# A change to a kernel

A Trainium2 kernel in raw Bass. Each change is traced through the code before it is run; then its result is given, and at the end why.

## The inputs

From the reference program:

~~~python
kernel_name = 'mk_xattn_ffn_d2_seqx_r4_6cc0a0'
~~~

The reference program's inputs, by name, type and shape:

~~~text
x: float32 [4, 512, 256]
ctx_768: float32 [4, 1024, 192]
L0_xattn_w_q: float32 [256, 1024]
L0_xattn_w_k: float32 [192, 1024]
L0_xattn_w_v: float32 [192, 1024]
L0_xattn_w_o: float32 [1024, 256]
L0_xattn_b_o: float32 [256]
L0_ffn_gate_weight: float32 [32, 256]
L0_ffn_e_score_correction_bias: float32 [32]
L0_ffn_experts_gate_up: float32 [32, 256, 256]
L0_ffn_experts_down: float32 [32, 256, 128]
L0_ffn_shared_gate_w: float32 [256, 256]
L0_ffn_shared_up_w: float32 [256, 256]
L0_ffn_shared_down_w: float32 [256, 256]
L1_xattn_Wq: float32 [256, 1024]
L1_xattn_Wk: float32 [192, 1024]
L1_xattn_Wv: float32 [192, 1024]
L1_xattn_Wo: float32 [1024, 256]
L1_xattn_bo: float32 [256]
L1_ffn_up: float32 [8, 512, 256]
L1_ffn_gate: float32 [8, 512, 256]
L1_ffn_down: float32 [8, 256, 512]
L1_ffn_router: float32 [8, 256]
L1_ffn_w_up_s: float32 [512, 256]
L1_ffn_w_gate_s: float32 [512, 256]
L1_ffn_w_down_s: float32 [256, 512]
~~~

## The kernel

This version passes the check below. Parts that the changes do not touch are left out, as marked.

~~~python
import concourse.bass as bass
from concourse import mybir
from contextlib import ExitStack
F32 = mybir.dt.float32
F32R = mybir.dt.float32r
I32 = mybir.dt.int32
ALU = mybir.AluOpType
ACT = mybir.ActivationFunctionType
AX = mybir.AxisListType
ds = bass.ds
P = 128
BATCH, SEQ, DIM = 4, 512, 256
SKV, CTXD = 1024, 192
HEADS, DH = 16, 64
TOK = BATCH * SEQ
NT = TOK // P
KD = DIM // P
HP = HEADS // 2
QT = SEQ // P
# ... lines 20 to 22 left out
BANK = 512
BLK = TOK // BANK
# ... lines 25 to 32 left out
SORTED = LAYERS[1]
TILES = NT + SORTED["experts"] - 1
HID = SORTED["per"] * P
ECOL = 2 * KD * HID + SORTED["per"] * DIM
def build(nc, x, ctx_top, ctx_bot, layer_in, out):
    stack = ExitStack()
    def scope():
        return ExitStack()
    with stack:
        def sb(where, name, shape, dt=F32):
            return where.enter_context(nc.sbuf_tensor(name, shape, dt))
        def sems(where, prefix, names):
            return {n: where.enter_context(nc.semaphore(f"{prefix}_{n}")) for n in names.split()}
        ident = sb(stack, "ident", [P, P])
        ones = sb(stack, "ones", [P, DH])
        xnT_hi = sb(stack, "xnT_hi", [P, KD, TOK], F32R)
        xnT_lo = sb(stack, "xnT_lo", [P, KD, TOK], F32R)
        xres = sb(stack, "xres", [P, NT, DIM])
        ctx_scope = stack.enter_context(scope())
        ctx_hi = sb(ctx_scope, "ctx_hi", [P, BATCH * SKV], F32R)
        ctx_lo = sb(ctx_scope, "ctx_lo", [P, BATCH * SKV], F32R)
        ctx_hl = sb(ctx_scope, "ctx_hl", [P, BATCH * SKV], F32R)
        sorted_x = nc.dram_tensor("sorted_x", (TILES * P, DIM), F32, kind="Internal").ap()
        sorted_y = nc.dram_tensor("sorted_y", (TILES * P, DIM), F32, kind="Internal").ap()
        psum = stack.enter_context(nc.psum_tensor("psum", [P, 8 * BANK], F32))
        x_tiles = x.rearrange("(t p) d -> p t d", p=P)
# ... lines 59 to 66 stand in the diff
                mean = sb(s, tag + "mean", [P, NT])
# ... lines 68 to 71 left out
                if keep is None:
                    xn, xn_groups = sb(s, tag + "xn", [P, 2, 2, DIM]), 2
# ... lines 74 to 83 stand in the diff
                    def group_bank(g):
                        return bank(g % 2).rearrange("p (k t) -> p k t", k=KD)
                    @block.sync
                    def _(sp):
                        if source is not None:
                            for half in range(2):
# ... lines 90 to 129 stand in the diff
                            pe.wait_ge(sem["id"], 3)
                        for g in range(NG):
                            pe.wait_ge(sem["xn"], g + 1)
                            if g >= 2:
                                pe.wait_ge(sem["lo"], g - 1)
# ... lines 135 to 140 left out
                    def _(dve):
# ... lines 142 to 147 left out
                        def link(ins):
                            nonlocal n
                            n += 1
                            ins.then_inc(sem["batch"], 1)
                            dve.wait_ge(sem["batch"], n)
# ... lines 153 to 176 left out
                        for g in range(NG):
                            if g + 1 < NG:
                                normalise(g + 1)
                            dve.wait_ge(sem["hi"], g + 1)
                            cols = slice(2 * g * P, 2 * (g + 1) * P)
# ... lines 182 to 197 stand in the diff
                w_split = sb(s, tag + "w_split", [P, 2, WCOL], F32R)
# ... lines 199 to 205 left out
                probs = sb(s, tag + "probs", [P, 2, KVT, SEQ])
# ... lines 207 to 213 stand in the diff
                    O, TOTAL = bank(4), bank(5)
                    PIECES = ["K0", "K1", "V0", "Q", "V1", "V2", "V3"]
                    RING = dict(K0=7, K1=6, V0=7, Q=6, V1=7, V2=6, V3=7, OUT0=6, OUT1=7, MT=6)
# ... lines 217 to 231 left out
                    def run(eng, segment):
                        segment(0, 0, first=True)
                        with eng.Fori(0, HP - 1) as hp:
                            for b in range(1, BATCH + 1):
                                segment(hp, b)
                        for b in range(1, BATCH):
                            segment(HP - 1, b, ahead=b < BATCH - 1)
# ... lines 239 to 241 left out
                        sp.dma_start(bias_sb, bias.partition_broadcast(P)).then_inc(sem["bias"], 16)
                        sp.dma_start(wo_sb[:, :], wo[0, :, :]).then_inc(sem["wo"], 16)
                        with sp.Fori(0, HP - 1) as hp:
                            sp.wait_ge(sem["wlo"], hp + 1)
# ... lines 246 to 251 left out
                    def _(pool):
# ... lines 253 to 258 left out
                        pool.wait_ge(sem["bias"], 16)
                        for t in range(NT):
                            nc.gpsimd.tensor_tensor(xres[:, t, :], xres[:, t, :], bias_sb, ALU.add).then_inc(sem["biased"], 1)
                        def accumulate(hp, b):
                            i = hp * BATCH
                            n = 0
                            for kv in range(1, KVT):
                                for h in range(2):
                                    pool.wait_ge(sem["exp"], i * 8 + (8 * b + 2 * (kv // 2) + h + 1))
                                    if kv > 1:
                                        pool.wait_ge(sem["acc"], i * (2 * KVT - 2) + ((2 * KVT - 2) * b + n - 1))
# ... lines 270 to 278 stand in the diff
                            act.wait_ge(sem["raw"], hp * 16 + 16)
                            nc.scalar.activation(w_hi, raw[:, :], ACT.Copy).then_inc(sem["whi"], 1)
                        def evacuate(piece, hp, b):
                            i, par = hp * BATCH, b % 2
                            src = bank(RING[piece])
# ... lines 284 to 295 left out
                            last.then_inc(sem["hi"], 1)
                        def max_rows(hp, b):
                            i, par = hp * BATCH, b % 2
                            act.wait_ge(sem["mt"], i + (b + 1))
                            for h in range(2):
                                nc.scalar.activation(q_lm[DH:DH + 1, par, h, :], bank(RING["MT"])[32 * h:32 * h + 1, :],
                                                     ACT.Copy, scale=-1.0).then_inc(sem["mrow"], 1)
                        def exps(hp, b, p):
                            i, h, kp = hp * BATCH, p % 2, p // 2
                            act.wait_ge(sem["qk"], i * 8 + (8 * b + p + 1))
# ... lines 306 to 334 stand in the diff
                        def low_parts(piece, hp, b):
                            i, par = hp * BATCH, b % 2
                            src = bank(RING[piece])
                            dve.wait_ge(sem["hi"], i * 3 + (3 * b + LOWS.index(piece) + 1))
# ... lines 339 to 348 left out
                            last.then_inc(sem["lo"], 1)
                        def values(piece, hp, b):
                            i, par, n = hp * BATCH, b % 2, VALUES.index(piece)
                            dst = v[:, par, 2 * n:2 * n + 2, :]
                            dve.wait_ge(sem["vh"], i * NV + (NV * b + n + 1))
                            nc.vector.tensor_tensor(dst, halves(piece)[:, :, 1, :], dst, ALU.add).then_inc(sem["v"], 1)
# ... lines 355 to 359 left out
                        def invert(hp, b):
                            i = hp * BATCH
                            dve.wait_ge(sem["total"], i + (b + 1))
                            nc.vector.reciprocal(inv[:, :], TOTAL).then_inc(sem["inv"], 1)
                        def normalise(hp, b):
                            i = hp * BATCH
# ... lines 366 to 380 stand in the diff
                            if not first:
                                invert(hp, b - 1)
                            for piece in PIECES:
                                if ahead:
                                    leave(piece, hp, b + 1)
                                if piece == "Q" and not first:
                                    normalise(hp, b - 1)
                            if b == BATCH - 2 and not isinstance(hp, int):
                                split_weights(hp + 1)
# ... lines 390 to 397 stand in the diff
                        for t in range(8):
                            maximum(0, 0, t)
# ... lines 400 to 407 stand in the diff
# ... lines 408 to 410 left out
                        def project(piece, hp, b, first=False):
                            i, batch = hp * BATCH, b % BATCH
                            dst = bank(RING[piece])
                            if piece in ("K0", "K1"):
                                if piece == "K0":
                                    if batch == 0:
                                        pe.wait_ge(sem["wlo"], hp + (b // BATCH + 1))
# ... lines 418 to 424 stand in the diff
                                last = split_product(dst, [(w_hi[:, WK[0]], ctx_hi[:, cols]), (w_hi[:, WK[0]], ctx_lo[:, cols]),
                                                           (w_lo[:, WK[0]], ctx_hi[:, cols]), (w_hi[:, WK[1]], ctx_hl[:, cols]),
                                                           (w_lo[:, WK[1]], ctx_hl[:, cols])])
                            elif piece == "Q":
                                pe.wait_ge(sem["lo"], i * 3 + (3 * b + 2))
                                rows = slice(batch * SEQ, (batch + 1) * SEQ)
# ... lines 431 to 437 left out
                                    pe.wait_ge(sem["lo"], i * 3 + (3 * b + 1))
                                elif piece == "V2":
                                    pe.wait_ge(sem["lo"], i * 3 + (3 * b + 3))
# ... lines 441 to 453 left out
                                pe.wait_ge(sem["lo"], i * 3 + (3 * b + 3))
# ... lines 455 to 484 left out
                        def pv(hp, b, kv):
                            i, par = hp * BATCH, b % 2
                            if kv == 0:
                                pe.wait_ge(sem["norm"], i + (b + 1))
# ... lines 489 to 495 left out
                                last.then_inc(sem["pv"], 1)
                        def total(hp, b):
                            i = hp * BATCH
                            pe.wait_ge(sem["acc"], i * (2 * KVT - 2) + (2 * KVT - 2) * (b + 1))
                            pe.wait_ge(sem["inv"], i + (b + 1))
                            for h in range(2):
                                last = nc.tensor.matmul(TOTAL[HEAD[h], :], ones[:, :], psums[:, h, :], start=True, stop=True)
                            last.then_inc(sem["total"], 1)
                        def output(hp, b, half, ahead=True):
                            i = hp * BATCH
                            if half == 0:
                                pe.wait_ge(sem["norm"], i + (b + 2))
                                pe.wait_ge(sem["wo"], (hp + b // BATCH) * 16 + 16)
                                if ahead:
                                    pe.wait_ge(sem["v"], i * NV + (NV * (b + 3) - 1))
                            elif ahead:
                                pe.wait_ge(sem["v"], i * NV + NV * (b + 3))
                            for n in range(2):
                                t = 2 * half + n
                                last = nc.tensor.matmul(bank(RING[f"OUT{half}"])[:, n * DIM:(n + 1) * DIM],
                                                        o_sb[:, t * P:(t + 1) * P], wo_sb[:, :], start=True, stop=True)
                            last.then_inc(sem["out"], 1)
                        def segment(hp, b, first=False, ahead=True):
                            for what in ORDER:
                                if isinstance(what, int):
                                    qk(hp, b, what)
                                elif what in PIECES:
                                    if ahead:
                                        project(what, hp, b + 1)
                                elif not first:
                                    pv(hp, b - 1, int(what[1]))
                            for t in range(8):
                                if ahead:
                                    score(hp, b + 1, t)
                                if not first and t >= 6:
                                    output(hp, b - 1, t - 6, ahead)
                                if t < KVT - LATE:
                                    pv(hp, b, t)
# ... lines 534 to 540 stand in the diff
                            project(piece, 0, 0, first=True)
# ... lines 542 to 545 left out
                        for kv in range(KVT - LATE, KVT):
# ... lines 547 to 559 stand in the diff
                top = sb(s, tag + "top", [P, NT, 8])
# ... lines 561 to 564 left out
                if place is not None:
                    slot_of, expert_of = place
                    earlier = sb(s, tag + "earlier", [P, P])
                    every = sb(s, tag + "every", [P, P])
                    index, slots, tile_expert = (sb(s, tag + n, [P, n_]) for n, n_ in
                                                 (("index", TILES), ("slots", NT), ("tile_expert", TILES)))
# ... lines 571 to 585 stand in the diff
                            nc.gpsimd.affine_select(out=earlier[:, :], in_=every[:, :], compare_op=ALU.is_gt, fill=0.0, base=0,
                                                    pattern=[[1, P]], channel_multiplier=-1).then_inc(sem["const"], 1)
# ... lines 588 to 620 stand in the diff
                            n += 1
                            ins.then_inc(sem["step"], 1)
                            dve.wait_ge(sem["step"], n)
# ... lines 624 to 643 left out
                        def sort_tokens():
                            nc.vector.memset(start[:, :, 0:1], 0.0).then_inc(sem["picked"], 1)
                            link(nc.vector.memset(index[:, :], 1.0))
                            link(nc.vector.tensor_tensor_scan(tile_expert[:, :], index[:, :], index[:, :], 0.0, ALU.mult, ALU.add))
                            link(nc.vector.tensor_scalar(index[:, :], tile_expert[:, :], -1.0, None, ALU.add))
# ... lines 649 to 655 stand in the diff
                            link(nc.vector.tensor_scalar(tiles[:, :], upto[:, :, NT - 1], 1.0 / P, None, ALU.mult))
# ... lines 657 to 666 left out
                            link(nc.vector.tensor_scalar(tiles[:, :], tiles[:, :], float(P), None, ALU.mult))
# ... lines 668 to 674 stand in the diff
                            link(nc.vector.tensor_copy(slot_of[:, :], slots[:, :]))
                        dve.wait_ge(sem["scores"], 1)
                        if G:
                            dve.wait_ge(sem["bias"], 16)
# ... lines 679 to 696 left out
                        first = cfg["shared"] * NT
# ... lines 698 to 700 left out
                        for c in range(per if place is None else 0):
                            link(nc.vector.tensor_copy(
                                weights_of[:, first:].rearrange("p (e c t) -> p c t e", c=per, t=NT)[:, c, :, :], sel[:, :, :]))
        def expert_phase(tag, chunks, packed, weights_of, xres, dispatch=None):
            with scope() as s:
                raw = sb(s, tag + "raw", [P, 2, MCOL])
                w_hi = sb(s, tag + "w_hi", [P, 2, MCOL], F32R)
                w_lo = sb(s, tag + "w_lo", [P, 2, MCOL], F32R)
                act_g = sb(s, tag + "act_g", [P, 2, BANK])
                hid = sb(s, tag + "hid", [P, 2, BANK])
                hid_hi = sb(s, tag + "hid_hi", [P, 4, BANK], F32R)
                hid_lo = sb(s, tag + "hid_lo", [P, 4, BANK], F32R)
                sem = sems(s, tag, "raw0 raw1 whi wlo gu silu mul hhi hlo down fma")
                sent = [s.enter_context(nc.semaphore(f"{tag}sent{n}")) for n in range(NT)] if dispatch else []
                UNITS = chunks * BLK
                ROUND = 2 * BLK
                ROUNDS = UNITS // ROUND
                TB = NT // BLK
                with nc.Block() as block:
                    def run(eng, unit):
                        unit(0, 0)
                        unit(0, 1)
                        with eng.Fori(0, ROUNDS - 1) as j:
                            for u in range(2, ROUND + 2):
                                unit(j, u)
                        for u in range(2, ROUND):
                            unit(ROUNDS - 1, u)
# ... lines 728 to 731 left out
                                sp.wait_ge(sem["wlo"], j * 2 + (par + 1))
# ... lines 733 to 735 left out
                    def _(pool):
                        pool.sem_inc(sem["wlo"], 2)
                        with pool.Fori(0, chunks // 2) as j:
                            for par in range(2):
                                pool.wait_ge(sem["whi"], j * 2 + (par + 1))
                                nc.gpsimd.tensor_tensor(w_lo[:, par, :], raw[:, par, :], w_hi[:, par, :], ALU.subtract)\
                                    .then_inc(sem["wlo"], 1)
                        if dispatch is not None:
                            rows, slot_of = dispatch
# ... lines 745 to 753 left out
                            nc.scalar.activation(w_hi[:, c % 2, :], raw[:, c % 2, :], ACT.Copy).then_inc(sem["whi"], 1)
# ... lines 755 to 758 left out
                                act.wait_ge(sem["down"], k + BLK * c)
                                split(j, c)
                            act.wait_ge(sem["gu"], k + (u + 1))
                            act.wait_ge(sem["mul"], k + (u + 1))
                            nc.scalar.activation(act_g[:, u % 2, :], bank(u % 2), ACT.Silu).then_inc(sem["silu"], 1)
                            act.wait_ge(sem["mul"], k + (u + 3))
                            act.wait_ge(sem["down"], k + (u + 1))
                            nc.scalar.activation(hid_hi[:, u % 4, :], hid[:, u % 2, :], ACT.Copy).then_inc(sem["hhi"], 1)
# ... lines 767 to 770 left out
                        dve.sem_inc(sem["mul"], 2)
                        dve.sem_inc(sem["fma"], 4)
                        def add(j, u):
                            k = j * ROUND
                            dve.wait_ge(sem["down"], k + (u + 5))
                            dve.wait_ge(sem["fma"], k + (u + 1))
# ... lines 777 to 782 left out
                            last.then_inc(sem["fma"], 1)
                        def unit(j, u):
                            k = j * ROUND
                            dve.wait_ge(sem["silu"], k + (u + 1))
                            nc.vector.tensor_tensor(hid[:, u % 2, :], bank(2 + u % 2), act_g[:, u % 2, :], ALU.mult)\
                                .then_inc(sem["mul"], 1)
                            if u >= 2:
                                add(j, u - 2)
                            dve.wait_ge(sem["hhi"], k + (u + 1))
                            nc.vector.tensor_tensor(hid_lo[:, u % 4, :], hid[:, u % 2, :], hid_hi[:, u % 4, :], ALU.subtract)\
                                .then_inc(sem["hlo"], 1)
# ... lines 794 to 798 left out
                        pe.sem_inc(sem["down"], 4)
# ... lines 800 to 803 left out
                                pe.wait_ge(sem["wlo"], j * 2 + (u // BLK + 3))
                            pe.wait_ge(sem["mul"], k + (u + 1))
# ... lines 806 to 813 left out
                            last.then_inc(sem["gu"], 1)
# ... lines 815 to 817 left out
                            pe.wait_ge(sem["hlo"], k + (u + 1))
                            pe.wait_ge(sem["fma"], k + (u + 3))
# ... lines 820 to 824 left out
                            last.then_inc(sem["down"], 1)
# ... lines 826 to 832 left out
        def sorted_phase(tag, weights, loaded, place, rows, xres, store):
# ... lines 834 to 837 left out
            with scope() as s:
# ... lines 839 to 848 left out
                with nc.Block() as block:
                    def there(r, u):
                        return not isinstance(r, int) or 0 <= 2 * r + u < TILES
                    def run(eng, step):
                        for u in (-1, 0, 1, 2):
                            step(0, u)
                        with eng.Fori(0, LOOP) as r:
                            for u in (3, 4):
                                step(r, u)
                        for u in range(3, TILES + 3 - 2 * LOOP):
                            step(LOOP, u)
# ... lines 860 to 894 left out
                                act.wait_ge(sem["gu"], k + (u + 2))
                                nc.scalar.activation(xsT[:, (u + 1) % 2, :], bank(5, KD * P), ACT.Copy).then_inc(sem["xcopy"], 1)
                            if there(r, u):
                                act.wait_ge(sem["gu"], k + (u + 3))
                                act.wait_ge(sem["mul"], k + (u + 1))
                                nc.scalar.activation(gated[:, u % 2, :], bank(u % 2), ACT.Silu).then_inc(sem["silu"], 1)
                            if there(r, u - 1):
                                act.wait_ge(sem["ht"], k + (u + 2))
                                act.wait_ge(sem["down"], k + u)
# ... lines 904 to 910 left out
                        dve.sem_inc(sem["mul"], 2)
# ... lines 912 to 915 left out
                                dve.wait_ge(sem["silu"], k + (u + 1))
                                dve.wait_ge(sem["ht"], k + (u + 1))
                                nc.vector.tensor_tensor(hid[:, u % 2, :], bank(2 + u % 2), gated[:, u % 2, :], ALU.mult)\
                                    .then_inc(sem["mul"], 1)
                            if there(r, u - 2):
                                dve.wait_ge(sem["down"], k + (u + 1))
# ... lines 922 to 928 left out
                    def _(pe):
# ... lines 930 to 935 left out
                        def step(r, u):
# ... lines 937 to 948 left out
                                pe.wait_ge(sem["mul"], k + (u + 1))
# ... lines 950 to 953 left out
                                last.then_inc(sem["gu"], 1)
                            if there(r, u - 1):
                                pe.wait_ge(sem["mul"], k + (u + 2))
# ... lines 957 to 961 left out
                            if there(r, u - 2):
# ... lines 963 to 968 left out
                                last.then_inc(sem["down"], 1)
                        run(pe, step)
        w = layer_in[0]
# ... lines 972 to 978 stand in the diff
            route_phase("L0r_", cfg, w["router"], w["router_bias"], weights_of)
            expert_phase("L0e_", chunks, w["experts"], weights_of, xres)
        w = layer_in[1]
        cfg = LAYERS[1]
        norm_phase("L1i_", xres)
        attention_phase("L1a_", w["attention"], w["out"], w["out_bias"], xres)
        ctx_scope.close()
        with scope() as s:
            weights_of = sb(s, "L1weights_of", [P, cfg["shared"] * NT])
            place = sb(s, "L1slot_of", [P, NT], I32), sb(s, "L1expert_of", [P, TILES], I32)
# ... lines 989 to 997 stand in the diff
# ... lines 998 to 1003 left out
        for hp in range(HP):
# ... lines 1005 to 1010 left out
    def chunk(gate, up, down):
        cols = [m[:, k * P:(k + 1) * P].T for m in (gate, up) for k in range(KD)]
        return np.concatenate(cols + [down.T], axis=1)
    def router(w):
# ... lines 1015 to 1049 left out
~~~

## The check

Each version is built for the chip and then run in the instruction-level simulator with its race detector on. The run must end, and the outputs must be finite and agree with the reference within bounds. A version can fail by a data race, a semaphore race, a deadlock, NaN or inf, wrong values, a read of memory that it has not written, or a refusal by the build. The simulator fills memory that was never written with NaN and refuses most reads of bytes that still belong to an earlier tile.

## Change 1, to the kernel above

~~~diff
--- before.py
+++ after.py
@@ -59,8 +59,9 @@
         out_tiles = out.rearrange("(t p) d -> p t d", p=P)
         def bank(n, width=BANK):
             return psum[:, n * BANK:n * BANK + width]
-        def norm_phase(tag, xres, source=None, keep=None, prefetch=None, clear=()):
+        def norm_phase(tag, xres, source=None, keep=None, wipe=None, clear=()):
             NG = NT // 2
+            STAGES = BATCH
             NCH = 2 * BATCH
             with scope() as s:
                 stats = sb(s, tag + "stats", [P, NT, 6])
@@ -74,10 +75,12 @@
                 else:
                     xn, xn_groups = keep[:, :, :].rearrange("p (g i) d -> p g i d", i=2), NG
                 if source is not None:
-                    stage = sb(s, tag + "stage", [P, 2, SKV])
+                    stage = sb(s, tag + "stage", [P, STAGES, SKV])
+                if wipe is not None:
                     zeros = sb(s, tag + "zeros", [P, DIM])
                 sem = sems(s, tag, "stat batch sqrt xn tr hi lo"
-                           + (" x0 x1 id staged0 staged1 chi clo zero cleared" if source is not None else ""))
+                           + (" x0 x1 id chi clo_top clo_rest " + " ".join(f"staged{n}" for n in range(STAGES)) if source is not None else "")
+                           + (" zero wiped" if wipe is not None else ""))
                 with nc.Block() as block:
                     def chunk(n):
                         return slice((n % BATCH) * SKV, (n % BATCH + 1) * SKV)
@@ -90,40 +93,47 @@
                                 tiles = slice(half * NG, (half + 1) * NG)
                                 sp.dma_start(xres[:, tiles, :], source[:, tiles, :]).then_inc(sem[f"x{half}"], 16)
                             for n in range(NCH):
-                                if n >= 2:
-                                    sp.wait_ge(sem["clo"], n - 1)
+                                if n >= STAGES:
+                                    sp.wait_ge(sem["clo_top"], n - STAGES + 1)
                                 src = ctx_top if n < BATCH else ctx_bot
-                                sp.dma_start(stage[:, n % 2, :], src[:, chunk(n)]).then_inc(sem[f"staged{n % 2}"], 16)
+                                sp.dma_start(stage[:, n % STAGES, :], src[:, chunk(n)]).then_inc(sem[f"staged{n % STAGES}"], 16)
+                        if wipe is not None:
                             sp.wait_ge(sem["zero"], 1)
-                            sp.dma_start(sorted_x.rearrange("(t p) d -> p t d", p=P),
-                                         zeros[:, :].unsqueeze(1).broadcast_to([P, TILES, DIM])).then_inc(sem["cleared"], 16)
-                            sp.wait_ge(sem["cleared"], 16)
+                            sp.dma_start(wipe.rearrange("(t p) d -> p t d", p=P),
+                                         zeros[:, :].unsqueeze(1).broadcast_to([P, wipe.shape[0] // P, DIM])).then_inc(sem["wiped"], 16)
+                            sp.wait_ge(sem["wiped"], 16)
                     @block.gpsimd
                     def _(pool):
                         for used in clear:
                             pool.sem_clear(used)
+                        if wipe is not None:
+                            nc.gpsimd.memset(zeros[:, :], 0.0).then_inc(sem["zero"], 1)
                         if source is not None:
                             nc.gpsimd.memset(ident[:, :], 0.0).then_inc(sem["id"], 1)
                             nc.gpsimd.memset(ones[:, :], 1.0).then_inc(sem["id"], 1)
-                            nc.gpsimd.memset(zeros[:, :], 0.0).then_inc(sem["zero"], 1)
                             pool.wait_ge(sem["id"], 2)
                             nc.gpsimd.affine_select(out=ident[:, :], in_=ident[:, :], compare_op=ALU.not_equal, fill=1.0, base=0,
                                                     pattern=[[-1, P]], channel_multiplier=1).then_inc(sem["id"], 1)
+                            for n in range(BATCH):
+                                pool.wait_ge(sem["chi"], n + 1)
+                                nc.gpsimd.tensor_tensor(ctx_lo[:, chunk(n)], stage[:, n, :], ctx_hi[:, chunk(n)], ALU.subtract)\
+                                    .then_inc(sem["clo_top"], 1)
                     @block.scalar
                     def _(act):
-                        if prefetch is not None:
-                            prefetch(act)
+                        def context(n):
+                            act.wait_ge(sem[f"staged{n % STAGES}"], 16 * (n // STAGES + 1))
+                            dst = ctx_hi if n < BATCH else ctx_hl
+                            nc.scalar.activation(dst[:, chunk(n)], stage[:, n % STAGES, :], ACT.Copy).then_inc(sem["chi"], 1)
+                        for n in range(BATCH if source is not None else 0):
+                            context(n)
                         act.wait_ge(sem["batch"], 8)
                         nc.scalar.activation(std[:, :], var[:, :], ACT.Sqrt).then_inc(sem["sqrt"], 1)
                         for g in range(NG):
                             act.wait_ge(sem["tr"], g + 1)
                             nc.scalar.activation(xnT_hi[:, :, 2 * g * P:2 * (g + 1) * P], group_bank(g), ACT.Copy)\
                                 .then_inc(sem["hi"], 1)
-                        if source is not None:
-                            for n in range(NCH):
-                                act.wait_ge(sem[f"staged{n % 2}"], 16 * (n // 2 + 1))
-                                dst = ctx_hi if n < BATCH else ctx_hl
-                                nc.scalar.activation(dst[:, chunk(n)], stage[:, n % 2, :], ACT.Copy).then_inc(sem["chi"], 1)
+                        for n in range(BATCH, NCH if source is not None else BATCH):
+                            context(n)
                     @block.tensor
                     def _(pe):
                         if source is not None:
@@ -182,16 +192,12 @@
                             nc.vector.tensor_tensor(xnT_lo[:, :, cols], group_bank(g), xnT_hi[:, :, cols], ALU.subtract)\
                                 .then_inc(sem["lo"], 1)
                         if source is not None:
-                            for n in range(NCH):
+                            for n in range(BATCH, NCH):
                                 dve.wait_ge(sem["chi"], n + 1)
-                                if n < BATCH:
-                                    nc.vector.tensor_tensor(ctx_lo[:, chunk(n)], stage[:, n % 2, :], ctx_hi[:, chunk(n)],
-                                                            ALU.subtract).then_inc(sem["clo"], 1)
-                                else:
-                                    nc.vector.tensor_tensor(ctx_hl[DH:P, chunk(n)], stage[DH:P, n % 2, :], ctx_hl[DH:P, chunk(n)],
-                                                            ALU.subtract).then_inc(sem["clo"], 1)
+                                nc.vector.tensor_tensor(ctx_hl[DH:P, chunk(n)], stage[DH:P, n % STAGES, :], ctx_hl[DH:P, chunk(n)],
+                                                        ALU.subtract).then_inc(sem["clo_rest"], 1)
         attention_sems = sems(stack, "a", "raw wo bias biased whi wlo one proj hi lo vh v score max mt mrow qk exp acc "
-                                          "total inv pv norm out added")
+                                          "total inv pv norm out ocopy added")
         def attention_phase(tag, weights, wo, bias, xres):
             with scope() as s:
                 raw = sb(s, tag + "raw", [P, WCOL])
@@ -207,7 +213,8 @@
                 psums = sb(s, tag + "psums", [P, 2, SEQ])
                 row_max = sb(s, tag + "row_max", [P, QT, P])
                 inv = sb(s, tag + "inv", [P, SEQ])
-                o_sb = sb(s, tag + "o_sb", [P, SEQ])
+                o_sb = inv
+                out_sb = sb(s, tag + "out_sb", [P, 2, 2 * DIM])
                 bias_sb = inv[:, 0:DIM]
                 sem = attention_sems
                 with nc.Block() as block:
@@ -270,9 +277,22 @@
                                     a = probs[:, h, 0, :] if kv == 1 else psums[:, h, :]
                                     nc.gpsimd.tensor_tensor(psums[:, h, :], a, probs[:, h, kv, :], ALU.add).then_inc(sem["acc"], 1)
                                     n += 1
-                        with pool.Fori(0, HP) as hp:
-                            for b in range(BATCH):
-                                accumulate(hp, b)
+                        def add_output(hp, b):
+                            o = hp * (2 * BATCH)
+                            for half in range(2):
+                                t = (b % BATCH) * QT + 2 * half
+                                rows = xres[:, t:t + 2, :].rearrange("p t d -> p (t d)")
+                                pool.wait_ge(sem["ocopy"], o + (2 * b + half + 3))
+                                pool.wait_ge(sem["added"], o + (2 * b + half + 3))
+                                nc.gpsimd.tensor_tensor(rows, out_sb[:, half, :], rows, ALU.add).then_inc(sem["added"], 1)
+                        def segment(hp, b, first=False, ahead=True):
+                            accumulate(hp, b)
+                            if not first:
+                                add_output(hp, b - 1)
+                        pool.wait_ge(sem["biased"], NT)
+                        pool.sem_inc(sem["added"], 2 * BATCH + 2)
+                        run(pool, segment)
+                        add_output(HP - 1, BATCH - 1)
                     @block.scalar
                     def _(act):
                         def split_weights(hp):
@@ -306,29 +326,36 @@
                             nc.scalar.activation(probs[:, h, 2 * kp:2 * kp + 2, :],
                                                  slot(p).rearrange("p (n q) -> p n q", n=2), ACT.Exp, scale=SCALE)\
                                 .then_inc(sem["exp"], 1)
+                        def copy_output(hp, b):
+                            o = hp * (2 * BATCH)
+                            for half in range(2):
+                                act.wait_ge(sem["out"], o + (2 * b + half + 1))
+                                act.wait_ge(sem["added"], o + (2 * b + half + 1 + 2 * BATCH))
+                                nc.scalar.activation(out_sb[:, half, :], bank(RING[f"OUT{half}"]), ACT.Copy).then_inc(sem["ocopy"], 1)
                         def segment(hp, b, first=False, ahead=True):
                             for what in ORDER:
                                 if isinstance(what, int):
                                     exps(hp, b, what)
                                 elif ahead and what in PIECES:
                                     evacuate(what, hp, b + 1)
-                            if ahead and b == BATCH - 2:
-                                if isinstance(hp, int):
-                                    return max_rows(hp, b + 1)
+                            if b == BATCH - 2 and not isinstance(hp, int):
                                 act.wait_ge(sem["proj"], hp * (NP * BATCH) + NP * BATCH)
                                 split_weights(hp + 1)
+                            if not first:
+                                copy_output(hp, b - 1)
                             if ahead:
                                 max_rows(hp, b + 1)
+                        act.sem_inc(sem["ocopy"], 2)
                         split_weights(0)
                         for piece in PIECES:
                             evacuate(piece, 0, 0)
                         max_rows(0, 0)
                         run(act, segment)
+                        copy_output(HP - 1, BATCH - 1)
                     @block.vector
                     def _(dve):
                         dve.sem_inc(sem["norm"], 1)
                         dve.sem_inc(sem["inv"], 1)
-                        dve.sem_inc(sem["added"], 2)
                         def split_weights(hp):
                             dve.wait_ge(sem["whi"], hp + 1)
                             nc.vector.tensor_tensor(w_lo, raw[:, :], w_hi, ALU.subtract).then_inc(sem["wlo"], 1)
@@ -366,15 +393,6 @@
                             dve.wait_ge(sem["inv"], i + (b + 2))
                             dve.wait_ge(sem["pv"], i + (b + 1))
                             nc.vector.tensor_tensor(o_sb[:, :], O, inv[:, :], ALU.mult).then_inc(sem["norm"], 1)
-                        def add_output(hp, b, half):
-                            i = hp * BATCH
-                            dve.wait_ge(sem["out"], i * 2 + (2 * b + half + 1))
-                            if b == 0 and half == 0 and isinstance(hp, int) and hp == 0:
-                                dve.wait_ge(sem["biased"], NT)
-                            t = (b % BATCH) * QT + 2 * half
-                            rows = xres[:, t:t + 2, :].rearrange("p t d -> p (t d)")
-                            dve.wait_ge(sem["lo"], i * 3 + (3 * b + 3))
-                            nc.vector.tensor_tensor(rows, bank(RING[f"OUT{half}"]), rows, ALU.add).then_inc(sem["added"], 1)
                         def leave(piece, hp, b):
                             (values if piece in VALUES else low_parts)(piece, hp, b)
                         def segment(hp, b, first=False, ahead=True):
@@ -390,8 +408,6 @@
                             for t in range(8):
                                 if ahead:
                                     maximum(hp, b + 1, t)
-                                if not first and t >= 6:
-                                    add_output(hp, b - 1, t - 6)
                         split_weights(0)
                         for piece in PIECES:
                             leave(piece, 0, 0)
@@ -400,8 +416,6 @@
                         run(dve, segment)
                         invert(HP - 1, BATCH - 1)
                         normalise(HP - 1, BATCH - 1)
-                        for half in range(2):
-                            add_output(HP - 1, BATCH - 1, half)
                     @block.tensor
                     def _(pe):
                         def split_product(dst, terms):
@@ -418,7 +432,7 @@
                                     if not first:
                                         pe.wait_ge(sem["v"], i * NV + NV * b)
                                         if b > 1:
-                                            pe.wait_ge(sem["added"], i * 2 + 2 * (b - 1))
+                                            pe.wait_ge(sem["ocopy"], i * 2 + 2 * (b - 1))
                                 elif not first:
                                     pe.wait_ge(sem["mrow"], i * 2 + 2 * b)
                                 cols = slice(batch * SKV + half_of(piece).start, batch * SKV + half_of(piece).stop)
@@ -534,7 +548,7 @@
                             total(hp, b)
                             if ahead:
                                 if not first:
-                                    pe.wait_ge(sem["added"], hp * (2 * BATCH) + (2 * b + 1))
+                                    pe.wait_ge(sem["ocopy"], hp * (2 * BATCH) + (2 * b + 1))
                                 transpose_max(hp, b + 1)
                         pe.wait_ge(sem["one"], 5)
                         for piece in PIECES:
@@ -547,13 +561,14 @@
                             pv(HP - 1, BATCH - 1, kv)
                         for half in range(2):
                             output(HP - 1, BATCH - 1, half, ahead=False)
-        def route_phase(tag, cfg, router, bias, weights_of, place=None):
+        def route_phase(tag, cfg, router, bias, weights_of, place=None, prefetch=None):
             E, per = cfg["experts"], cfg["per"]
             G = cfg["groups"]
             with scope() as s:
                 rt = sb(s, tag + "rt", [P, KD, E])
-                rt_hi = sb(s, tag + "rt_hi", [P, KD, E], F32R)
-                rt_lo = sb(s, tag + "rt_lo", [P, KD, E], F32R)
+                rt_hi = sb(s, tag + "rt_hi", [P, KD, P], F32R)
+                rt_lo = sb(s, tag + "rt_lo", [P, KD, P], F32R)
+                logits_T = sb(s, tag + "logits_T", [E, BLK, BANK])
                 scores = sb(s, tag + "scores", [P, NT, E])
                 choice = sb(s, tag + "choice", [P, NT, E])
                 eq, gt, sel, start = (sb(s, tag + n, [P, NT, E]) for n in ("eq", "gt", "sel", "start"))
@@ -571,15 +586,19 @@
                     held, upto, over = (sb(s, tag + n, [P, E, NT]) for n in ("held", "upto", "over"))
                     tiles, end = (sb(s, tag + n, [P, E]) for n in ("tiles", "end"))
                     past = sb(s, tag + "past", [P, TILES, E])
-                sem = sems(s, tag, "rt hi lo logits scores step" + (" bias" if G else "") + (" const picked counted" if place else ""))
+                sem = sems(s, tag, "rt pad hi lo logits copied turned scores step" + (" bias" if G else "") + (" const picked counted" if place else ""))
                 with nc.Block() as block:
                     @block.sync
                     def _(sp):
                         sp.dma_start(rt[:, :, :], router).then_inc(sem["rt"], 16)
+                        if prefetch is not None:
+                            prefetch(sp)
                         if G:
                             sp.dma_start(bias_sb[:, :], bias.partition_broadcast(P)).then_inc(sem["bias"], 16)
                     @block.gpsimd
                     def _(pool):
+                        for part in (rt_hi, rt_lo):
+                            nc.gpsimd.memset(part[:, :, :].bitcast(F32), 0.0).then_inc(sem["pad"], 1)
                         if place is not None:
                             nc.gpsimd.memset(every[:, :], 1.0).then_inc(sem["const"], 1)
                             pool.wait_ge(sem["const"], 1)
@@ -588,33 +607,42 @@
                     @block.scalar
                     def _(act):
                         act.wait_ge(sem["rt"], 16)
-                        nc.scalar.activation(rt_hi[:, :, :], rt[:, :, :], ACT.Copy).then_inc(sem["hi"], 1)
-                        act.wait_ge(sem["logits"], 1)
-                        nc.scalar.activation(scores[:, :, :], bank(0, NT * E).rearrange("p (t e) -> p t e", e=E),
+                        act.wait_ge(sem["pad"], 2)
+                        nc.scalar.activation(rt_hi[:, :, 0:E], rt[:, :, :], ACT.Copy).then_inc(sem["hi"], 1)
+                        for blk in range(BLK):
+                            act.wait_ge(sem["logits"], blk + 1)
+                            nc.scalar.activation(logits_T[:, blk, :], bank(blk)[0:E, :], ACT.Copy).then_inc(sem["copied"], 1)
+                        act.wait_ge(sem["turned"], 1)
+                        nc.scalar.activation(scores[:, :, :], bank(BLK, NT * E).rearrange("p (t e) -> p t e", e=E),
                                              ACT.Sigmoid if G else ACT.Copy).then_inc(sem["scores"], 1)
                     @block.tensor
                     def _(pe):
                         pe.wait_ge(sem["lo"], 1)
-                        for t in range(NT):
-                            rows = slice(t * P, (t + 1) * P)
+                        for blk in range(BLK):
+                            rows = slice(blk * BANK, (blk + 1) * BANK)
                             n = 0
                             for k in range(KD):
-                                for a, w in ((xnT_hi, rt_hi), (xnT_lo, rt_hi), (xnT_hi, rt_lo)):
-                                    last = nc.tensor.matmul(bank(0)[:, t * E:(t + 1) * E], a[:, k, rows], w[:, k, :],
-                                                            start=n == 0, stop=n == 3 * KD - 1)
+                                for w, a in ((rt_hi, xnT_hi), (rt_hi, xnT_lo), (rt_lo, xnT_hi)):
+                                    last = nc.tensor.matmul(bank(blk), w[:, k, :], a[:, k, rows], start=n == 0, stop=n == 3 * KD - 1)
                                     n += 1
-                        last.then_inc(sem["logits"], 1)
+                            last.then_inc(sem["logits"], 1)
+                        for t in range(NT):
+                            blk, n = divmod(t, NT // BLK)
+                            pe.wait_ge(sem["copied"], blk + 1)
+                            last = nc.tensor.transpose(bank(BLK)[:, t * E:(t + 1) * E], logits_T[:, blk, n * P:(n + 1) * P],
+                                                       ident[0:E, 0:E])
+                        last.then_inc(sem["turned"], 1)
                         if place is not None:
                             pe.wait_ge(sem["const"], 2)
                             pe.wait_ge(sem["picked"], 1)
                             picked = sel[:, :, :].rearrange("p t e -> p (t e)")
-                            nc.tensor.matmul(bank(1, NT * E), earlier[:, :], picked, start=True, stop=True)
-                            nc.tensor.matmul(bank(2, NT * E), every[:, :], picked, start=True, stop=True)\
+                            nc.tensor.matmul(bank(BLK + 1, NT * E), earlier[:, :], picked, start=True, stop=True)
+                            nc.tensor.matmul(bank(BLK + 2, NT * E), every[:, :], picked, start=True, stop=True)\
                                 .then_inc(sem["counted"], 1)
                     @block.vector
                     def _(dve):
                         dve.wait_ge(sem["hi"], 1)
-                        nc.vector.tensor_tensor(rt_lo[:, :, :], rt[:, :, :], rt_hi[:, :, :], ALU.subtract).then_inc(sem["lo"], 1)
+                        nc.vector.tensor_tensor(rt_lo[:, :, 0:E], rt[:, :, :], rt_hi[:, :, 0:E], ALU.subtract).then_inc(sem["lo"], 1)
                         n = 0
                         def link(ins):
                             nonlocal n
@@ -649,7 +677,7 @@
                             link(nc.vector.memset(over[:, :, :], 1.0))
                             link(nc.vector.memset(over[:, :, 0:1], 0.0))
                             dve.wait_ge(sem["counted"], 1)
-                            link(nc.vector.tensor_copy(held[:, :, :], bank(2, NT * E).rearrange("p (t e) -> p e t", e=E)))
+                            link(nc.vector.tensor_copy(held[:, :, :], bank(BLK + 2, NT * E).rearrange("p (t e) -> p e t", e=E)))
                             link(nc.vector.tensor_tensor_scan(upto[:, :, :].rearrange("p e t -> p (e t)"),
                                                               over[:, :, :].rearrange("p e t -> p (e t)"),
                                                               held[:, :, :].rearrange("p e t -> p (e t)"), 0.0, ALU.mult, ALU.add))
@@ -668,7 +696,7 @@
                             link(nc.vector.tensor_tensor(upto[:, :, :], upto[:, :, :], held[:, :, :], ALU.subtract))
                             link(nc.vector.tensor_tensor(upto[:, :, :], upto[:, :, :],
                                                          tiles[:, :].unsqueeze(2).broadcast_to([P, E, NT]), ALU.add))
-                            link(nc.vector.tensor_tensor(gt[:, :, :], bank(1, NT * E).rearrange("p (t e) -> p t e", e=E),
+                            link(nc.vector.tensor_tensor(gt[:, :, :], bank(BLK + 1, NT * E).rearrange("p (t e) -> p t e", e=E),
                                                          upto[:, :, :].rearrange("p e t -> p t e"), ALU.add))
                             link(nc.vector.tensor_tensor(gt[:, :, :], gt[:, :, :], sel[:, :, :], ALU.mult))
                             link(nc.vector.reduce_sum(slots[:, :], gt[:, :, :], axis=AX.X))
@@ -972,7 +1000,7 @@
         cfg = LAYERS[0]
         norm_phase("n_", xres, x_tiles)
         attention_phase("L0a_", w["attention"], w["out"], w["out_bias"], xres)
-        norm_phase("L0n_", xres, clear=attention_sems.values())
+        norm_phase("L0n_", xres, wipe=sorted_x, clear=attention_sems.values())
         with scope() as s:
             chunks = cfg["experts"] * cfg["per"] + cfg["shared"]
             weights_of = sb(s, "L0weights_of", [P, chunks * NT])
@@ -989,9 +1017,9 @@
             rows = sb(s, "L1rows", [P, NT, DIM])
             weights = sb(s, "L1weights", [P, cfg["experts"], ECOL])
             loaded = s.enter_context(nc.semaphore("L1loaded"))
-            norm_phase("L1n_", xres, keep=rows, prefetch=lambda act: act.dma_start(
+            norm_phase("L1n_", xres, keep=rows)
+            route_phase("L1r_", cfg, w["router"], None, weights_of, place, lambda sp: sp.dma_start(
                 weights[:, :, :], w["sorted"].rearrange("e p c -> p e c")).then_inc(loaded, 16))
-            route_phase("L1r_", cfg, w["router"], None, weights_of, place)
             expert_phase("L1e_", cfg["shared"], w["experts"], weights_of, xres, (rows, place[0]))
             sorted_phase("L1s_", weights, loaded, place, rows, xres, out_tiles)
 def kernel(**inputs):
~~~

### Trace

1. The diff in order.
- `norm_phase`: `STAGES = 4`, `stage` grows to four slots, and `clo` splits into `clo_top` (Pool) and `clo_rest` (DVE). The context split for n<4 moves ahead of the norm on ACT. `zeros` moves under `wipe`.
- `attention_phase` buffers: semaphore `ocopy` is added, `o_sb = inv`, and `out_sb [P,2,512]` is new.
- Pool gains `segment` and `add_output` (writes `xres`, counts on `added`), starting with `sem_inc(added, 10)`.
- ACT gains `copy_output` (banks 6 and 7 to `out_sb`, counts on `ocopy`), starting with 2. Its weight split no longer returns early.
- DVE loses `add_output` and the initial `added` 2.
- PE waits on `ocopy` in place of `added` in K0 and before `transpose_max`.
- `route_phase`: padded `rt_hi`/`rt_lo`, `logits_T`, banks 0-3 for logits, bank 4 for transposes, banks 5 and 6 for counts, semaphores `pad copied turned`, and a prefetch on SP.
- Calls: `wipe=sorted_x` at L0n, and the prefetch moves to L1r.

2. Context staging. SP issues n=0..3 freely. For n=4 it waits `clo_top` ≥ 1, which is Pool's subtraction of slot 0, and that waited `chi` ≥ 1, so ACT has read the slot too. For n=7 it waits 4. `staged0` goes 16 then 32, and the second DMA is issued only after the first was consumed. DVE handles n=4..7 after `chi` ≥ n+1, in place on `ctx_hl[DH:P]`. ACT waits on n=4 after the norm; Pool needs only `chi` 1..4, which come first. No cycle appears.

3. Wipe. Pool's memset of `zeros` increments `zero`, SP waits 1, and the DMA is awaited at 16. In the first phase no `zero` semaphore exists and none is used. `zeros` is allocated under `wipe`, like its users. This closes.

4. Is `o_sb = inv` overwritten while PE reads it? `normalise(b)` multiplies O by `inv` elementwise onto itself after `inv` ≥ i+b+2. The next writer is `invert(b+1)`, waiting `total` ≥ i+b+2. PE issues `output(hp, b, ...)` at t=6,7 of segment b+1 and `total(hp, b+1)` after it. The Trainium skill's TensorE page says matmuls start and complete in program order, so the `total` increment covers the output's reads. The bias alias closes too: Pool waits `biased` ≥ NT before `run`, and `invert(0,0)` depends on `acc` from that run.

5. Counts for the new pipeline, with X = 8hp+2b+half.
- ACT copy X waits `out` ≥ X+1 and `added` ≥ X+9. With 10 initially, X=0 and X=1 pass. X=2 needs 11, one add done, which is the reader of `out_sb[:, 0]`. Generally adds 0..X-2 are done, so the slot is free.
- Pool add X waits `ocopy` ≥ X+3, which with the initial 2 means X+1 copies. It waits `added` ≥ X+3, so adds 0..X-8 are done, the previous head pair on the same `xres` rows.
- The loops give b-1 = 0..3 per head pair in the Fori, then 0..2 and the closing `add_output(HP - 1, BATCH - 1)`.
Each add is made once.

6. Deadlock? ACT in segment b performs exps(b), then copies b-1. PE's `output(b-1)` precedes `total(b)` and does not need that copy. Pool's accumulate(b) precedes its add(b-1). The wait before `transpose_max` needs copy (b-1,0), which ACT reaches before `max_rows(b+1)`. At b=2 the weight split waits for `proj` of projections already issued in ORDER. The printed waits contain no cycle.

7. Bank reuse in the steady state. K0 uses bank 7 and waits `ocopy` ≥ 2i+2(b-1). With 2 initially, in segment s (b=s+1) this means 2s-2 copies, through (s-2, half 1). Bank 6 for MT: `ocopy` ≥ 8hp+2b+1 is 2b-1 copies, through (b-1, half 0). Both match. In segment (HP-1,3), `output(2)` reuses bank 7 with no projection between. ACT's copy(1) precedes `max_rows(3)`; the qk wait that would use `mrow` lies in lines left out, so that link is not visible.

8. The end of the run: is bank 6 free at the closing output? In segment (HP-1, 3) `ahead` is False, so
`if ahead: if not first: pe.wait_ge(sem["ocopy"], ...)`
is skipped. PE wrote `output(HP-1, 2, 0)` to bank 6 and `output(HP-1, 2, 1)` to bank 7 in that segment. It then issues `total(3)`, the late `pv`, and
`output(HP - 1, BATCH - 1, half, ahead=False)`,
which writes banks 6 and 7 again. Its printed waits are `norm` ≥ i+5 and `wo`.

9. Does `norm` carry ACT's reads of those banks? The chain back is as follows. `normalise(3)` waits `inv` and `pv(3)`. `invert(3)` waits `total(3)`. `total(3)` waits `acc` of accumulate(3) and `inv(2)`. accumulate(3) waits `exp` of batch 3. ACT issues all `exps(3)` in ORDER and only afterwards `copy_output(HP-1, 2)`. Pool's `add_output(2)`, which does wait for that copy, stands after accumulate(3), so `acc` proves only copies up to batch 1. DVE now has no access to OUT banks. No printed edge runs from copy(2, 0) or copy(2, 1) to the last output.

10. Why this was closed earlier: DVE itself ran `add_output(HP-1, 2, half)` in segment 3, before `invert(3)` and `normalise(3)`, and PE waited for `norm`. Moving the PSUM reader to ACT removed that edge without a replacement. The two rewritten `ocopy` waits cover only segments with `ahead`. Lines 542 to 545 stand before the late `pv` calls and are left out; nothing printed shows a wait there.

11. How real is it? The copy normally starts as soon as `out` arrives, while PE still has late `pv`, and DVE a reciprocal and a multiply. The overlap may not occur in nominal timing, but nothing enforces it. Delayed copy(2,1) also waits on Pool's `added`. The access pair is ACT read against TensorE write on the same bank and all quadrants, which the Trainium skill's PSUM page names as a collision and a hazard to be guarded by semaphore.

12. Route. Both pads are written before ACT's `rt_hi` (`pad` ≥ 2), and DVE's `rt_lo` follows through `hi`. Matmul [128,128] by [128,512] fills one bank. ACT copies rows 0:E after `logits` blk+1. Transposes read E partitions with `ident[0:E, 0:E]` into bank 4, after `copied`. `scores` waits `turned`. Counts go to banks 5 and 6, and the DVE reads are renamed to match. The memset through `bitcast(F32)` of an F32R tile is zero data; the Trainium skill does not say whether a builder check objects.

13. Prefetch on SP writes `weights`, allocated in the outer scope; the destination is not read before `loaded`, whose wait is in lines left out. `logits_T` adds 8 KiB per partition, but the full total cannot be formed.

14. Weighing. The routing, staging and steady-state counts close on the printed waits. The one open fault is the last output of each attention phase, overwriting banks 6 and 7 with ACT's copy of the previous batch unordered. A detector working from ordering edges should report it in the first layer. A detector that needs actual overlap in time might miss it. The forecast is a data race on PSUM.

Verdict before the run: it fails with a data race (chance of passing: 27 in 100).

### Result

The version failed with a data race.

~~~text
PsumBankConflict: PSUM bank conflict (core 0): PE WRITE(psum) and the earlier Activation READ(psum) both use PSUM bank 6, partitions 0-31, and nothing orders them: the earlier instruction is Activation instruction #726 and engine PE is only synchronized with Activation instructions through #725.
Prior Instruction I-1414 : ACT Activation wait:S[a_added]>=69 out=[dt.float32@L0a_out_sb_set:[[1024, 128], [1, 512]]] in=[dt.float32@psum_set+3072:[[4096, 128], [1, 512]], 0, 1, 0] func=ActivationFunctionType.Copy  update:S[a_ocopy]++1
Current Instruction I-3383 :  PE Matmult wait:S[a_wo]>=128 out=[dt.float32@psum_set+3072:[[4096, 128], [1, 256]]] in=[dt.float32@L0a_wo_set:[[256, 128], [1, 256]], dt.float32@L0a_inv_set:[[512, 128], [1, 128]]] start_tensor_calc=True stop_tensor_calc=True tile_size=(128, 128) tile_position=(0, 0) 
~~~

## Trying a fix

Steps 8 to 10 found it. `wait:S[a_added]>=69` is X+9 with X=60, so instruction #726 is `copy_output`'s copy (HP-1, 2, 0) from bank 6; I-3383 is the closing output. Both closing banks need `ocopy` 2+62=64.

~~~diff
--- before.py
+++ after.py
@@ -560,4 +560,5 @@
                         for kv in range(KVT - LATE, KVT):
                             pv(HP - 1, BATCH - 1, kv)
+                        pe.wait_ge(sem["ocopy"], HP * (2 * BATCH))
                         for half in range(2):
                             output(HP - 1, BATCH - 1, half, ahead=False)
~~~

The wait for 64 orders both closing writes after copies X=60 and X=61. Those copies need `out` from segment 3 and adds through X=59, none of which waits for the closing output, so no cycle arises. Uncounted copies X=62 and X=63 follow that output, hence the wait. The remaining risk is a hidden fault in later phases, chiefly the padded routing; its printed waits close. Chance of passing: 85 in 100.

The patched version stopped with an error in the simulator.

~~~text
RuntimeError: Attempt to update semaphore #142 L1s_back14 in software dma but it must start at 0 and instead its value is 32
~~~

### A second try, on top of the first

The PSUM conflict is gone; a later fault that it hid now shows. The message says `L1s_back14`, semaphore #142, held 32 before its software DMA. The change adds ten semaphores: one to attention, one to `n_`, two to `L0n_` and three to each route phase. Likely the count of never-used numbers runs out in the last phase, and #142 comes back from a closed scope, whose exit resets nothing. The value fits `n_staged3`: two DMAs of 16, never cleared. A repair that saves at least those ten takes no more semaphore allocations than the passing kernel did. Holding the norm semaphores on `stack` and using each set twice saves fourteen: `L1i_` reuses the set of `n_`, which `L0n_` clears, and `L1n_` reuses that of `L0n_`, which `L1i_` clears. `attention_sems` already works this way.

~~~diff
--- before.py
+++ after.py
@@ -60,5 +60,5 @@
         def bank(n, width=BANK):
             return psum[:, n * BANK:n * BANK + width]
-        def norm_phase(tag, xres, source=None, keep=None, wipe=None, clear=()):
+        def norm_phase(tag, xres, source=None, keep=None, wipe=None, clear=(), sem=None):
             NG = NT // 2
             STAGES = BATCH
@@ -79,5 +79,5 @@
                 if wipe is not None:
                     zeros = sb(s, tag + "zeros", [P, DIM])
-                sem = sems(s, tag, "stat batch sqrt xn tr hi lo"
+                sem = sem or sems(stack, tag, "stat batch sqrt xn tr hi lo"
                            + (" x0 x1 id chi clo_top clo_rest " + " ".join(f"staged{n}" for n in range(STAGES)) if source is not None else "")
                            + (" zero wiped" if wipe is not None else ""))
@@ -197,4 +197,5 @@
                                 nc.vector.tensor_tensor(ctx_hl[DH:P, chunk(n)], stage[DH:P, n % STAGES, :], ctx_hl[DH:P, chunk(n)],
                                                         ALU.subtract).then_inc(sem["clo_rest"], 1)
+            return sem
         attention_sems = sems(stack, "a", "raw wo bias biased whi wlo one proj hi lo vh v score max mt mrow qk exp acc "
                                           "total inv pv norm out ocopy added")
@@ -1000,7 +1001,7 @@
         w = layer_in[0]
         cfg = LAYERS[0]
-        norm_phase("n_", xres, x_tiles)
+        first_sems = norm_phase("n_", xres, x_tiles)
         attention_phase("L0a_", w["attention"], w["out"], w["out_bias"], xres)
-        norm_phase("L0n_", xres, wipe=sorted_x, clear=attention_sems.values())
+        second_sems = norm_phase("L0n_", xres, wipe=sorted_x, clear=[*attention_sems.values(), *first_sems.values()])
         with scope() as s:
             chunks = cfg["experts"] * cfg["per"] + cfg["shared"]
@@ -1010,5 +1011,5 @@
         w = layer_in[1]
         cfg = LAYERS[1]
-        norm_phase("L1i_", xres)
+        norm_phase("L1i_", xres, clear=second_sems.values(), sem=first_sems)
         attention_phase("L1a_", w["attention"], w["out"], w["out_bias"], xres)
         ctx_scope.close()
@@ -1019,5 +1020,5 @@
             weights = sb(s, "L1weights", [P, cfg["experts"], ECOL])
             loaded = s.enter_context(nc.semaphore("L1loaded"))
-            norm_phase("L1n_", xres, keep=rows)
+            norm_phase("L1n_", xres, keep=rows, sem=second_sems)
             route_phase("L1r_", cfg, w["router"], None, weights_of, place, lambda sp: sp.dma_start(
                 weights[:, :, :], w["sorted"].rearrange("e p c -> p e c")).then_inc(loaded, 16))
~~~

The program takes four fewer semaphore allocations than the passing kernel, so `L1s_back14` should again get an unused number. Each reused set is cleared in a block that does not use it, with an attention phase between clear and reuse for both sets. The risks are that the allocator works otherwise than inferred, that a clear is reported as a race, or a fault in the sorted phase. Chance of passing: 84 in 100.

The patched version passed the check.

The run confirms that the check now passes; the patched version was not run on a chip. The `ocopy` wait cures the bank fault, and sharing, if the allocator works as inferred, keeps `L1s_back14` off a used number; neither undoes the change. Bank 6 alone needs 63, so half 0 gives up a possible overlap with copy 61. "with an attention phase between clear and reuse for both sets" is false for `first_sems`: only L0's route and expert phases lie between. The allocator's behaviour and `n_staged3` were guesses: the value 32 fits `n_staged0` to `n_staged3` alike, since each takes two DMAs.

## Why change 1 failed

The deciding rule of the first fault is in the message and in the PSUM page of the Trainium skill: two engines on one bank and quadrant need an order. Before the change DVE's own `add_output` read the bank ahead of its last `normalise`, so `norm` covered it.

On a chip an overlap raises `PSUM_COLLISION` and colliding reads mostly return wrong data. No order forbids it there, though the overlap depends on timing (not run).

The second fault falls under another rule, given by the second message and by the DMA page of the Trainium skill: a software DMA's semaphore must be 0 at its first DMA use. The kernel before the change took ten fewer allocations and passed. That the extra ten led to a used number is likely, since the allocator is not printed; the pass after the total fell below the original agrees with it.

The trace in hindsight. The forecast was right. Steps 8 and 9 decided it, and they hold: they name bank 6, the closing output and the unordered batch 2 copy. Step 9's "DVE now has no access to OUT banks" is true only of the outputs held there: `low_parts` and `values` still read banks 6 and 7 for projected pieces, though not in segment (HP-1, 3), so the chain stands.

Step 10's reliance on nothing being hidden in lines 542 to 545 is settled by the first message. Step 14's doubt whether the checker needs real overlap is settled too: it reports missing order. Step 7 left bank 7 at `output(2)` open on hidden lines; the patch adds no wait there, and the patched version passed without a report on it. Step 6 leaned on the unprinted `ORDER`, and step 13 on the unprinted `loaded` wait; the pass speaks for both.

Step 12 left open whether a builder check objects to the memset, and step 13 left the memory total open; the version was built and reached the simulator, so neither stopped it.

Step 14's "The one open fault" was too narrow. The second run showed another in the sorted phase, and no step had counted the semaphores that the change adds.

To carry over. When the reader of a PSUM bank moves to another engine, recheck each later writer of that bank for a wait on the new reader, above all in the last pass and the tail calls where an `ahead` flag skips the steady-state waits. Count the semaphores that a change adds as well, and clear any set before its second use.
